# Coarser routing groups, a new row-scatter schedule, and later issue steps for the output scatters

A Trainium2 kernel in raw Bass, reviewed for correctness before it was run.

## The reference

~~~python
import numpy as np
import jax
import jax.numpy as jnp
def _softmax(x, axis=-1):
    return jax.nn.softmax(x, axis=axis)
def _gelu(x):
    return jax.nn.gelu(x, approximate=True)
def _silu(x):
    return jax.nn.silu(x)
def _sigmoid(x):
    return jax.nn.sigmoid(x)
def _layernorm(x, axis=-1, eps=1e-05):
    m = jnp.mean(x, axis=axis, keepdims=True)
    v = jnp.var(x, axis=axis, keepdims=True)
    return (x - m) / jnp.sqrt(v + eps)
def _scatter_add(tgt, idx, src, axis=0):
    return tgt.at[idx].add(src)
def _segment_sum(src, seg, n):
    return jax.ops.segment_sum(src, seg, n)
kernel_name = 'mk_flamingo_gated_d1_seqx_r8_3ce19a'
def setup_inputs(seed: int=0):
    np.random.seed(seed)
    _w = jnp.asarray
    def _rec_inputs():
        import jax
        import jax.numpy as jnp
        _rk = jax.random.key(seed)
        x = -0.0002928 + 1 * jax.random.normal(jax.random.fold_in(_rk, 1), (64, 64, 128), jnp.float32)
        _lenS = 64 - jax.random.randint(jax.random.fold_in(_rk, 7), (64,), 0, max(1, 64 // 4) + 1, jnp.int32)
        _lenS2 = 64 - jax.random.randint(jax.random.fold_in(_rk, 8), (64,), 0, max(1, 64 // 4) + 1, jnp.int32)
        _ctx_1024P = jax.random.normal(jax.random.fold_in(_rk, 11), (64, 16, 128), jnp.float32)
        _ctx_1024c = jax.random.dirichlet(jax.random.fold_in(_rk, 511), 0.3 * jnp.ones((16,), jnp.float32), (64, 64))
        _ctx_1024t = jnp.einsum('bsk,bkd->bsd', _ctx_1024c, _ctx_1024P)
        _ctx_1024t = _ctx_1024t * jax.lax.rsqrt(jnp.mean(jnp.square(_ctx_1024t)) + 1e-12) * 0.953939
        ctx_1024 = -1.39393e-06 + 0.999914 * (_ctx_1024t + 0.3 * jax.random.normal(jax.random.fold_in(_rk, 611), (64, 64, 128), jnp.float32))
        _validS = jnp.arange(64)[None, :] < _lenS[:, None]
        _validS2 = jnp.arange(64)[None, :] < _lenS2[:, None]
        _causal = jnp.tril(jnp.ones((64, 64), dtype=bool))
        mask_Bx1xS2_if1 = jnp.where(jnp.ones((64, 1, 64), dtype=bool), 1, 0).astype(jnp.int32)
        _g = jax.random.normal(jax.random.fold_in(_rk, 9001), (2, 1), jnp.float32)
        _g = jnp.sign(_g) * jnp.maximum(jnp.abs(_g), 1.0) + (_g == 0) * 1.0
        g_xattn = _g[0]
        g_ffn = _g[1]
        return (x, ctx_1024, mask_Bx1xS2_if1, g_xattn, g_ffn)
    x, ctx_1024, mask_Bx1xS2_if1, g_xattn, g_ffn = _rec_inputs()
    def _L0_xattn_setup():
        import math
        import jax, jax.numpy as jnp
        import numpy as np
        N_HEADS = 16
        NEG_INF = -1000000000.0
        def _rope(x):
            hd = x.shape[-1]
            S = x.shape[-2]
            half = hd // 2
            div_term = jnp.exp(jnp.arange(half, dtype=jnp.float32) * -(math.log(10000.0) / half))
            ang = jnp.arange(S, dtype=jnp.float32)[:, None] * div_term[None, :]
            cos, sin = (jnp.cos(ang), jnp.sin(ang))
            xr = x.reshape(x.shape[:-1] + (half, 2))
            xe, xo = (xr[..., 0], xr[..., 1])
            re = xe * cos - xo * sin
            im = xe * sin + xo * cos
            return jnp.stack([re, im], axis=-1).reshape(x.shape)
        key = jax.random.key(seed)
        ks = jax.random.split(key, 12)
        B, S, D = (2, 256, 128)
        std = 1.0 / math.sqrt(D)
        inp = {'query': jax.random.normal(ks[0], (B, S, D), jnp.float32), 'key': jax.random.normal(ks[1], (B, S, D), jnp.float32), 'value': jax.random.normal(ks[2], (B, S, D), jnp.float32), 'mask': jnp.ones((B, 1, S), jnp.int32), 'Wq': jax.random.normal(ks[3], (D, D), jnp.float32) * std, 'bq': jax.random.normal(ks[4], (D,), jnp.float32) * std, 'Wk': jax.random.normal(ks[5], (D, D), jnp.float32) * std, 'bk': jax.random.normal(ks[6], (D,), jnp.float32) * std, 'Wv': jax.random.normal(ks[7], (D, D), jnp.float32) * std, 'bv': jax.random.normal(ks[8], (D,), jnp.float32) * std, 'Wo': jax.random.normal(ks[9], (D, D), jnp.float32) * std, 'bo': jax.random.normal(ks[10], (D,), jnp.float32) * std}
        return inp
    _L0_xattn_all = _L0_xattn_setup()
    _L0_xattn_in = {k: v for k, v in _L0_xattn_all.items() if k in ('Wq', 'bq', 'Wk', 'bk', 'Wv', 'bv', 'Wo', 'bo')}
    del _L0_xattn_all
    def _L0_ffn_setup():
        import jax, jax.numpy as jnp
        import numpy as np
        B, S, D, F, E = (4, 256, 128, 512, 8)
        key = jax.random.key(seed)
        ks = jax.random.split(key, 7)
        s1 = 1.0 / np.sqrt(D)
        s2 = 1.0 / np.sqrt(F)
        x = jax.random.normal(ks[0], (B, S, D), dtype=jnp.float32)
        W1 = jax.random.uniform(ks[1], (E, D, F), jnp.float32, -s1, s1)
        b1 = jax.random.uniform(ks[2], (E, F), jnp.float32, -s1, s1)
        W2 = jax.random.uniform(ks[3], (E, F, D), jnp.float32, -s2, s2)
        b2 = jax.random.uniform(ks[4], (E, D), jnp.float32, -s2, s2)
        Wr = jax.random.uniform(ks[5], (D, E), jnp.float32, -s1, s1)
        br = jax.random.uniform(ks[6], (E,), jnp.float32, -s1, s1)
        return {'x': x, 'W1': W1, 'b1': b1, 'W2': W2, 'b2': b2, 'Wr': Wr, 'br': br}
    _L0_ffn_all = _L0_ffn_setup()
    _L0_ffn_in = {k: v for k, v in _L0_ffn_all.items() if k in ('W1', 'b1', 'W2', 'b2', 'Wr', 'br')}
    del _L0_ffn_all
    return {'x': x, 'ctx_1024': ctx_1024, 'mask_Bx1xS2_if1': mask_Bx1xS2_if1, 'g_xattn': g_xattn, 'g_ffn': g_ffn, 'L0_xattn_Wq': _L0_xattn_in['Wq'], 'L0_xattn_bq': _L0_xattn_in['bq'], 'L0_xattn_Wk': _L0_xattn_in['Wk'], 'L0_xattn_bk': _L0_xattn_in['bk'], 'L0_xattn_Wv': _L0_xattn_in['Wv'], 'L0_xattn_bv': _L0_xattn_in['bv'], 'L0_xattn_Wo': _L0_xattn_in['Wo'], 'L0_xattn_bo': _L0_xattn_in['bo'], 'L0_ffn_W1': _L0_ffn_in['W1'], 'L0_ffn_b1': _L0_ffn_in['b1'], 'L0_ffn_W2': _L0_ffn_in['W2'], 'L0_ffn_b2': _L0_ffn_in['b2'], 'L0_ffn_Wr': _L0_ffn_in['Wr'], 'L0_ffn_br': _L0_ffn_in['br']}
def reference(x, ctx_1024, mask_Bx1xS2_if1, g_xattn, g_ffn, L0_xattn_Wq, L0_xattn_bq, L0_xattn_Wk, L0_xattn_bk, L0_xattn_Wv, L0_xattn_bv, L0_xattn_Wo, L0_xattn_bo, L0_ffn_W1, L0_ffn_b1, L0_ffn_W2, L0_ffn_b2, L0_ffn_Wr, L0_ffn_br):
    import jax
    import jax.numpy as jnp
    def _L0_xattn_ref(query, key, value, mask, Wq, bq, Wk, bk, Wv, bv, Wo, bo):
        import math
        import jax, jax.numpy as jnp
        import numpy as np
        N_HEADS = 16
        NEG_INF = -1000000000.0
        def _rope(x):
            hd = x.shape[-1]
            S = x.shape[-2]
            half = hd // 2
            div_term = jnp.exp(jnp.arange(half, dtype=jnp.float32) * -(math.log(10000.0) / half))
            ang = jnp.arange(S, dtype=jnp.float32)[:, None] * div_term[None, :]
            cos, sin = (jnp.cos(ang), jnp.sin(ang))
            xr = x.reshape(x.shape[:-1] + (half, 2))
            xe, xo = (xr[..., 0], xr[..., 1])
            re = xe * cos - xo * sin
            im = xe * sin + xo * cos
            return jnp.stack([re, im], axis=-1).reshape(x.shape)
        B, S, D = query.shape
        H = N_HEADS
        hd = D // H
        def proj(x, W, b):
            return (x @ W.T + b).reshape(B, S, H, hd).transpose(0, 2, 1, 3)
        q = proj(query, Wq, bq)
        k = proj(key, Wk, bk)
        v = proj(value, Wv, bv)
        q = _rope(q)
        k = _rope(k)
        scores = jnp.einsum('bhqd,bhkd->bhqk', q, k) / math.sqrt(hd)
        m = mask[:, :, None, :]
        scores = jnp.where(m == 0, NEG_INF, scores)
        p_attn = jax.nn.softmax(scores, axis=-1)
        x = jnp.einsum('bhqk,bhkd->bhqd', p_attn, v)
        x = x.transpose(0, 2, 1, 3).reshape(B, S, D)
        return x @ Wo.T + bo
    def _L0_ffn_ref(x, W1, b1, W2, b2, Wr, br):
        import jax, jax.numpy as jnp
        import numpy as np
        B, S, D, F, E = (4, 256, 128, 512, 8)
        b, s, d = x.shape
        e = Wr.shape[1]
        logits = x @ Wr + br
        idx = jnp.argmax(logits, axis=-1)
        probs = jax.nn.softmax(logits, axis=-1)
        gates = jnp.take_along_axis(probs, idx[..., None], axis=-1)[..., 0]
        xf = x.reshape(-1, d)
        idxf = idx.reshape(-1)
        gf = gates.reshape(-1)
        out = jnp.zeros_like(xf)
        for ei in range(e):
            h = jax.nn.gelu(xf @ W1[ei] + b1[ei], approximate=False)
            y = h @ W2[ei] + b2[ei]
            mask = (idxf == ei).astype(xf.dtype)
            out = out + y * (gf * mask)[:, None]
        return out.reshape(b, s, d)
    x = x + jnp.tanh(g_xattn[0]) * _L0_xattn_ref(_layernorm(x, axis=-1), ctx_1024, ctx_1024, mask_Bx1xS2_if1, L0_xattn_Wq, L0_xattn_bq, L0_xattn_Wk, L0_xattn_bk, L0_xattn_Wv, L0_xattn_bv, L0_xattn_Wo, L0_xattn_bo)
    x = x + jnp.tanh(g_ffn[0]) * _L0_ffn_ref(_layernorm(x, axis=-1), L0_ffn_W1, L0_ffn_b1, L0_ffn_W2, L0_ffn_b2, L0_ffn_Wr, L0_ffn_br)
    return x
_drawn_inputs = setup_inputs
def setup_inputs(seed=0):
    import zlib
    import numpy as np
    out = dict(_drawn_inputs(seed))
    spreads = {}
    factors = {'L0_xattn_bq': 3.559,
     'L0_xattn_bk': 6.037,
     'L0_ffn_b1': 8.0,
     'L0_ffn_b2': 8.0,
     'L0_ffn_br': 4.38}
    for name, (base, spread) in spreads.items():
        noise = np.random.default_rng([zlib.crc32(name.encode()), seed]).standard_normal(out[name].shape)
        drawn = base * np.exp(spread * noise) if base else spread * noise
        out[name] = jnp.asarray(drawn.astype(out[name].dtype))
    for name, factor in factors.items():
        out[name] = (out[name] * factor).astype(out[name].dtype)
    return out
~~~

## The kernel before

This version passed the check below.

Parts that the change does not touch are left out, as marked.

~~~python
import math
from contextlib import ExitStack
import numpy as np
import concourse.bass as bass
from concourse import mybir
F32 = mybir.dt.float32
F16 = mybir.dt.float16
I32 = mybir.dt.int32
ALU = mybir.AluOpType
ACT = mybir.ActivationFunctionType
AX = mybir.AxisListType
PE_ENGINE, SP_ENGINE = mybir.EngineType.PE, mybir.EngineType.SP
P = 128
B, S, D = 64, 64, 128
H, HD = 16, 8
T = B * S // P
NE, FF = 8, 512
FC = FF // P
NS = T + NE - 1
NA = 4
STK = 32
ROW_MASK = 25
MASKED = -60000.0
SCALE = 1.0 / math.sqrt(HD)
EPS = 1e-5
OUT_OF_RANGE = 8192
RING = 4
GOT = 24
W_SCALE = 64.0
QX = D + NE
ROW = 144
R_LOGIT, R_MEAN, R_VAR, R_STD, R_GATE, R_ID = 128, 136, 137, 138, 139, 140
CAP = 33 * P
SORTED = NE * CAP + P
GRP = 4
CHUNKS = ((0, 4), (4, 8), (8, 16), (16, 24), (24, 32))
GROUPS = ((0, 4), (4, 10), (10, 16), (16, 22), (22, 28), (28, 32))
EARLY = 3
SPLIT = GROUPS[EARLY][1]
N1 = math.ceil((SPLIT * P - NE * (P - 1)) / P)
N2 = NS - N1
F0 = SPLIT + 13
STEPS = F0 + NS + 3
FRING = 16
C_ID, C_COS, C_SIN, C_IOTA, C_REV, C_POW, C_EPS, NCF = 0, 128, 136, 144, 184, 192, 193, 194
K_ID, K_TRI, K_ONE, K_EXP, K_SEL, K_BASE, NCH = 0, 128, 256, 384, 1408, 2432, 2440
def constants():
    f = np.zeros((P, NCF), np.float32)
    h = np.zeros((P, NCH), np.float16)
    r = np.arange(P)
    f[:, C_ID:C_ID + P] = np.eye(P)
    half = HD // 2
    div = np.exp(np.arange(half, dtype=np.float32) * np.float32(-(math.log(10000.0) / half)))
    ang = (np.arange(S, dtype=np.float32)[:, None] * div[None, :]).astype(np.float32)
    cos, sin = np.cos(ang.astype(np.float64)), np.sin(ang.astype(np.float64))
    c = np.repeat(cos, 2, axis=1)
    s = np.stack([-sin, sin], axis=-1).reshape(S, HD)
    f[:, C_COS:C_COS + HD] = np.tile(c, (P // S, 1))
    f[:, C_SIN:C_SIN + HD] = np.tile(s, (P // S, 1))
    f[:, C_IOTA:C_IOTA + NS] = np.arange(NS)[None, :]
    f[:, C_REV:C_REV + NE] = NE - np.arange(NE)[None, :]
    f[:, C_POW] = -0.5
    f[:, C_EPS] = EPS
    h[:, K_ID:K_ID + P] = np.eye(P)
    h[:, K_TRI:K_TRI + P] = r[:, None] < r[None, :]
    h[:, K_ONE:K_ONE + P] = 1
    e = h[:, K_EXP:K_EXP + NE * P].reshape(P, NE, P)
    for i in range(NE):
        e[i, i, :] = 1
        e[32 + i, i, :] = 1
    sel = h[:, K_SEL:K_SEL + 8 * P].reshape(P, 8, P)
    for j in range(8):
        for hh in range(2):
            sel[2 * j + hh, j, S * hh:S * hh + S] = -1
    h[:, K_BASE:K_BASE + NE] = (CAP // P) * np.arange(NE)[None, :]
    ids = (P * np.arange(T)[None, :] + r[:, None]).astype(np.int32)
    return f, h, ids
def wait(eng, sem, n):
    if n > 0:
        eng.wait_ge(sem, n)
def alone(eng, passed):
    eng.sem_inc(passed, 1)
def build(nc, x, ctx_t, mask, g_x, g_f, Wq, bq, Wk, bk, Wv, bv, Wo, bo, W1, W1r, W2, b2, Wr, br,
          x_t, WoN, const_f, const_h, const_i, rows, out):
    stack = ExitStack()
    with stack:
        def sb(name, shape, dt=F32):
            return stack.enter_context(nc.sbuf_tensor(name, shape, dt))
        def sem(name):
            return stack.enter_context(nc.semaphore(name))
        cf = sb("cf", [P, NCF])
        ch = sb("ch", [P, NCH], F16)
        ids = sb("ids", [P, T], I32)
        ident = cf[:, C_ID:C_ID + P]
        cos_t = cf[:, C_COS:C_COS + HD]
        sin_t = cf[:, C_SIN:C_SIN + HD]
        ident_h = ch[:, K_ID:K_ID + P]
        tri_h = ch[:, K_TRI:K_TRI + P]
        ones_h = ch[:, K_ONE:K_ONE + P]
        exp_h = ch[:, K_EXP:K_EXP + NE * P].rearrange("p (e n) -> p e n", e=NE)
        sel_h = ch[:, K_SEL:K_SEL + 8 * P].rearrange("p (j n) -> p j n", j=8)
        base_h = ch[:, K_BASE:K_BASE + NE]
        pick = exp_h[:, 0, :]
        avg = sb("avg", [P, P])
        wq_t = sb("wq_t", [P, D])
        wk_t = sb("wk_t", [P, D])
        wr_n = sb("wr_n", [P, NE])
        wqx = sb("wqx", [P, QX])
        wkv = sb("wkv", [P, 2 * D])
        id_wr = sb("id_wr", [P, QX])
        wo_t = sb("wo_t", [P, D])
        wo_n = sb("wo_n", [P, D])
        wo_x = sb("wo_x", [P, QX])
# ... lines 114 to 148 left out
        WIN = 2 * H * STK + 8
# ... lines 150 to 172 left out
        oh = sb("oh", [P, T, NE], F16)
        ohsum = sb("ohsum", [P, len(GROUPS) + 1, NE], F16)
        ohpart = sb("ohpart", [P, len(GROUPS), NE])
        place = sb("place", [P, T, NE])
        dest = sb("dest", [P, T])
# ... lines 178 to 187 left out
        jump = sb("jump", [P, 2, NE - 1])
        te_c = sb("te_c", [1, NS, NE - 1])
        off_c = sb("off_c", [1, NS, NE - 1])
        te_f = sb("te_f", [1, NS])
        te_i = sb("te_i", [1, NS], I32)
        first = sb("first", [1, NS])
        off_f = sb("off_f", [1, 2, NS])
        off_i = sb("off_i", [1, NS], I32)
        blank = sb("blank", [P, ROW])
        blank_i = blank[:, :].bitcast(I32)
# ... lines 198 to 203 left out
        ps = [stack.enter_context(nc.psum_tensor(f"ps{i}", [P, 1024], F32)) for i in range(4)]
# ... lines 205 to 208 left out
        ps_op = bank[4][:, P:P + QX]
        ps_rank = [bank[6 if g <= EARLY else 1][:, 136:136 + 8 * NE] for g in range(len(GROUPS))]
        ps_end = [bank[n][:, 208:208 + NE] for n in (6, 1)]
        ps_stk = bank[5].bitcast(F16)
        ps_mx = bank[5].bitcast(F16)[:, 0:P]
        ps_q = bank[6][:, 0:D]
        ps_lx = bank[6][:, D:QX]
        ps_qx = bank[6][:, 0:QX]
        ps_kv = bank[6][:, 2 * D:4 * D]
        ps_o = bank[7][:, 0:2 * P]
        ps_oT = bank[7][:, 2 * P:4 * P]
        s_wq, s_wkv, s_wr, s_const, s_cf, s_mk, s_qb, s_kb, s_vo, s_late, s_bld, s_ids = (sem(n) for n in (
            "wq_loaded", "wkv_loaded", "wr_loaded", "const16_loaded", "const32_loaded", "mask_loaded", "query_bias_loaded",
            "key_bias_loaded", "output_weights_loaded", "late_weights_loaded", "expert_biases_loaded", "ids_loaded"))
        s_x = [sem(f"x_loaded{c}") for c in range(len(CHUNKS))]
        s_xt = [sem(f"columns_loaded{c}") for c in range(len(CHUNKS))]
        s_w1ld = [sem(f"w1_loaded{i}") for i in range(2)]
        s_w2ld, s_w1c, s_w1hi, s_w1lo = (sem(n) for n in ("w2_loaded", "w1_last_row_taken_off", "w1_hi_made", "w1_lo_made"))
        (s_avg, s_kz, s_z0, s_z1, s_bq, s_mn, s_mb, s_means, s_wc, s_ks, s_tg, s_prep, s_c, s_cs, s_bh, s_idc,
         s_blank, s_oh0, s_wow) = (sem(n) for n in (
             "averager_made", "kbd_zeroed", "biases_zeroed", "stacks_zeroed", "key_bias_split", "mask_steps", "mask_made",
             "means_made", "weights_centred", "key_weights_scaled", "gates_ready", "setup_steps",
             "output_bias_made", "output_bias_split", "expert_biases_split", "ids_copied", "blank_rows_made",
             "count_base_ready", "output_router_scaled"))
        s_vz, s_v1, s_kz2, s_cz = sem("value_buffers_zeroed"), sem("value_ones_made"), sem("kbd_second_half_zeroed"), sem("output_bias_zeroed")
        s_wox, s_const2, s_idw, s_zb = sem("output_router_made"), sem("selectors_loaded"), sem("identity_copied"), sem("expert_biases_zeroed")
        kbd_ld = [sem(f"kbd_loaded{i}") for i in range(RING)]
        (bn_s, bn_a, rv1, rs1, qkv_done, qe_ev, lx_ev, k_ev, v_ev, rope1, rope2, rope_done, hi_done, lo_done, mrow,
         stk_done, kT_ev, qT_ev, s_done, mx_done, mxT_done, mxT_ev, st_done, p_rdy, pv_done, o_ev, oT_done, rden_done,
         on_done, onT_done, onT_ev, op_done, x2_done, bn2_s, bn2_a) = (sem(n) for n in (
             "stats", "mean_var", "var_eps", "rstd_made", "projected", "q_scaled", "router_part_copied", "k_copied", "v_copied",
             "rope_cos", "rope_sin", "rope_made", "hi_made", "lo_made", "mask_row_made", "stacks_transposed",
             "kT_copied", "qT_copied", "scores_made", "max_made", "max_transposed", "max_copied", "scoresT_made",
             "probs_made", "pv_made", "o_copied", "o_transposed", "rden_made", "o_normalised", "on_transposed", "on_copied",
             "attn_projected", "x2_made", "stats2", "mean_var2"))
        (g_var, g_std, g_step, g_dif, g_exp, g_oh, g_sum, g_rank, g_dest, g_gate, g_end, g_endi, g_off, g_te, g_read) = (
            sem(n) for n in (
                "route_var_eps", "route_rstd", "route_step", "route_differences", "route_exp", "route_onehot",
                "route_counted", "route_ranks", "route_places", "route_gates", "route_ends", "route_ends_copied",
                "tile_offsets", "tile_experts", "route_ranks_read"))
        r_logit, r_first, r_dest = (sem(n) for n in ("route_logit_steps", "route_first_steps", "route_place_steps"))
        g_sent = [sem("early_rows_scattered"), sem("late_rows_scattered")]
        g_fill = sem("blank_rows_stored")
        sp_passed, pool_passed, act_passed = sem("sp_passed"), sem("pool_passed"), sem("act_passed")
        f_z, f_T, f_hi, f_lo, f_h, f_gelu, f_y, f_fin = (sem(n) for n in (
            "ffn_normalised", "ffn_transposed", "ffn_hi", "ffn_lo", "ffn_hidden", "ffn_gelu", "ffn_y", "ffn_final"))
        f_got = [sem(f"ffn_pair_loaded{i}") for i in range(GOT // 2)]
        f_st = [sem(f"ffn_pair_scattered{i}") for i in range(FRING // 2)]
        ct_d = ctx_t.rearrange("d (t n) -> d t n", n=P)
        xt_d = x_t.rearrange("d (t n) -> d t n", n=P)
        x_d = x.rearrange("b s d -> (b s) d").rearrange("(t p) d -> p t d", p=P)
        out_d = out.rearrange("b s d -> (b s) d")
        vec = lambda a: a.rearrange("(o n) -> o n", o=1)
        def chunk_of(t):
            return next(c for c, (a, b) in enumerate(CHUNKS) if a <= t < b)
        def heads(a, first, n):
            return a[:, first:first + n * STK].rearrange("p (h r) -> p h r", r=STK)
        def q_stack(par):
            return heads(stk[:, par, :], 0, H)
        def k_stack(par):
            return heads(stk[:, par, :], H * STK + 8, H)
        def over_h(a, n):
            return a.rearrange("p (o d) -> p o d", o=1).broadcast_to([P, n, HD])
        def pipeline(step):
            for i in range(STEPS):
                step(i)
        def live(t):
            return 0 <= t < T
        def tile(u):
            return 0 <= u < NS
        def t_bank(u):
            return 6 if u < 4 else 6 + u % 2
        def y_bank(u):
            return 5 if u < 4 else (5, 0)[u % 2]
        def pair(u):
            return (u + N1 % 2) // 2
        def pair_count(u, ring):
            return 16 * sum(1 for v in range(NS) if pair(v) % ring == pair(u) % ring and pair(v) <= pair(u))
        def used(which, u):
            return max((v + 1 for v in range(u) if which(v) == which(u)), default=0)
        GROUP_AT = {b - 1 + 6: g for g, (a, b) in enumerate(GROUPS)}
        STATS_AT = {i: (4 + 2 * i, 5 + 2 * i) if i < 4 else (i + 8,) for i in range(T - 8)}
        RSTD_AT = {1: 1, 3: 2, 7: 3, 11: 4, 15: 5, 19: 6, 23: 7}
        SCATTER_AT = {**{i: 1 for i in (*range(14, 18), *range(20, 32))}, 32: 3, 33: 3, 38: 2, 39: 2, 40: 2, 42: 2, 43: 2}
        EXPERT_AT = {4 + 3 * e: e for e in range(NE)}
        block = stack.enter_context(nc.Block())
        @block.sync
        def _(sp):
            sp.dma_start(wq_t[:, :], Wq).then_inc(s_wq, 16)
            sp.dma_start(wr_n[:, :], Wr).then_inc(s_wr, 16)
            a, b = CHUNKS[0]
            sp.dma_start(x_all[:, a:b, 0:D], x_d[:, a:b, :]).then_inc(s_x[0], 16)
            sp.dma_start(wk_t[:, :], Wk).then_inc(s_wkv, 16)
            sp.dma_start(mask_i[:, :], mask).then_inc(s_mk, 16)
            sp.wait_ge(s_z0, 1)
            for r in (0, 32):
                sp.dma_start(bk_f[r:r + 1, :], vec(bk)).then_inc(s_kb, 16)
            sp.dma_start(bq_bc[:, :], vec(bq).partition_broadcast(P)).then_inc(s_qb, 16)
            sp.dma_start(ch[:, K_EXP + P:], const_h[:, K_EXP + P:]).then_inc(s_const2, 16)
            a, b = CHUNKS[1]
            sp.dma_start(x_all[:, a:b, 0:D], x_d[:, a:b, :]).then_inc(s_x[1], 16)
            sp.dma_start(wo_t[:, :], Wo).then_inc(s_vo, 16)
            sp.dma_start(wo_n[:, :], WoN).then_inc(s_vo, 16)
            sp.dma_start(bv_bc[:, :], vec(bv).partition_broadcast(P)).then_inc(s_vo, 16)
            sp.dma_start(bo_col[:, :], bo.rearrange("(p o) -> p o", o=1)).then_inc(s_vo, 16)
            sp.dma_start(gates[:, 0:1], vec(g_x).partition_broadcast(P)).then_inc(s_late, 16)
            sp.dma_start(gates[:, 1:2], vec(g_f).partition_broadcast(P)).then_inc(s_late, 16)
            sp.dma_start(br_bc[:, :], vec(br).partition_broadcast(P)).then_inc(s_late, 16)
            a, b = CHUNKS[2]
            sp.dma_start(x_all[:, a:b, 0:D], x_d[:, a:b, :]).then_inc(s_x[2], 16)
            def rows_of(c):
                a, b = CHUNKS[c]
                sp.dma_start(x_all[:, a:b, 0:D], x_d[:, a:b, :]).then_inc(s_x[c], 16)
            def columns_of(c):
                a, b = CHUNKS[c]
                sp.dma_start(xt_all[:, a:b, :], xt_d[:, a:b, :]).then_inc(s_xt[c], 16)
            def context_of(c):
                a, b = CHUNKS[c]
                sp.dma_start(ct_all[:, a:b, :], ct_d[:, a:b, :]).then_inc(s_xt[c], 16)
            def step(i):
                t = i - 1
                if live(t):
                    s, par = t % RING, t % 2
                    sp.wait_ge(kT_ev, t + 1)
                    alone(sp, sp_passed)
                    if t < RING:
                        sp.wait_ge(s_kz if t < 2 else s_kz2, 1)
                        alone(sp, sp_passed)
                    wait(sp, st_done, t - RING + 1)
                    alone(sp, sp_passed)
                    for g in range(4):
                        r = slice(STK * g, STK * g + STK)
                        sp.dma_start(kbd[r, s, g // 2, :, g % 2, :],
                                     kT[r, par, :, :].rearrange("p a (b k) -> p (a b) k", b=2)).then_inc(kbd_ld[s], 16)
                if i in (3, 9, 15):
                    columns_of(2 + (i - 3) // 6)
                if i in (5, 11, 17):
                    context_of(2 + (i - 5) // 6)
                if i in (6, 12):
                    rows_of(3 + (i - 6) // 6)
                if i == 2:
                    sp.dma_start(ids[:, :], const_i).then_inc(s_ids, 16)
                if i == 14:
                    sp.wait_ge(s_zb, 1)
                    alone(sp, sp_passed)
                    for r in (0, 32):
                        sp.dma_start(b2_f[r:r + NE, :], b2).then_inc(s_bld, 16)
                if i in EXPERT_AT:
                    e = EXPERT_AT[i]
                    wait(sp, s_w1lo, e - 1)
                    alone(sp, sp_passed)
                    sp.dma_start(w1_f[:, e % 2, :], W1[e, :, :]).then_inc(s_w1ld[e % 2], 16)
                    sp.dma_start(w1_r[:, e % 2, :], W1r[e, :, :]).then_inc(s_w1ld[e % 2], 16)
                    sp.dma_start(w2_f[:, e, :, :], W2[e, :, :].rearrange("(c p) d -> p c d", p=P)).then_inc(s_w2ld, 16)
            pipeline(step)
            def row_tile(t, slot, offset):
                wait(sp, f_fin, t - GOT + 1)
                alone(sp, sp_passed)
                if t >= GOT:
# ... lines 368 to 371 left out
            def row_tiles(a, b):
                for t in range(a, b):
                    if (t - a) % 8 == 0:
                        n = min(8, b - t)
                        offs = nc.values_load_multi_w_load_instructions(
                            off_i[0:1, t:t + n], engines=[SP_ENGINE], min_val=0, max_val=SORTED - P,
                            skip_runtime_bounds_check_because="a tile starts in the region of its expert or on the last blank rows")[1]
                    row_tile(t, t % GOT, offs[(t - a) % 8])
            sp.wait_ge(g_off, 1)
# ... lines 381 to 392 left out
            sp.wait_ge(g_off, 2)
            alone(sp, sp_passed)
            sp.wait_ge(g_sent[1], 16 * (T - SPLIT))
            alone(sp, sp_passed)
            sp.wait_ge(g_fill, 16 * NE)
            alone(sp, sp_passed)
            row_tiles(N1, NS)
        @block.gpsimd
        def _(pool):
            pool.memset(avg[:, :], 1.0 / P).then_inc(s_avg, 1)
            pool.memset(vx[:, :, :, :, :], 0.0).then_inc(s_vz, 1)
            pool.memset(kbd[:, 0:2, :, :, :, :], 0.0).then_inc(s_kz, 1)
            pool.wait_ge(s_cf, 16)
            def rstd_of(c):
                ts = slice(c * GRP, (c + 1) * GRP)
                pool.wait_ge(rv1, c + 1)
                pool.tensor_tensor(rstd[:, ts, :], rvar[:, ts, :],
                                   cf[:, C_POW:C_POW + 1].rearrange("p (o n) -> p o n", o=1).broadcast_to([P, GRP, 1]),
                                   ALU.pow).then_inc(rs1, 1)
            def rstd2_of(g):
                a, b = GROUPS[g]
                pool.wait_ge(g_var, g + 1)
                pool.tensor_tensor(x_all[:, a:b, R_STD:R_STD + 1], rvar2[:, a:b, :],
                                   cf[:, C_POW:C_POW + 1].rearrange("p (o n) -> p o n", o=1).broadcast_to([P, b - a, 1]),
                                   ALU.pow).then_inc(g_std, 1)
            rstd_of(0)
            sent = [0]
            def scatter():
                t = sent[0]
                g = next(n for n, (a, b) in enumerate(GROUPS) if a <= t < b)
                pool.wait_ge(g_dest, g + 1)
                pool.wait_ge(g_gate, g + 1)
                alone(pool, pool_passed)
                pool.indirect_dma_start(
                    out=rows, out_offset=bass.IndirectOffsetOnAxis(ap=dest_i[:, t:t + 1], axis=0),
                    in_=x_all[:, t, :], in_offset=None,
                    bounds_check=SORTED - 1, oob_is_err=False).then_inc(g_sent[t >= SPLIT], 16)
                sent[0] += 1
            def step(i):
                t = i - 1
                if live(t):
                    par = t % 2
                    pool.wait_ge(hi_done, 2 * t + 2)
                    wait(pool, stk_done, t - 1)
                    f = rot[:, par, :].rearrange("p (h d) -> p h d", d=HD)
                    win = heads(stk[:, par, :], 0, 2 * H)
                    pool.tensor_tensor(win[:, :, 16:24], f, win[:, :, 8:16], ALU.subtract).then_inc(lo_done, 1)
                if i - 1 in GROUP_AT:
                    rstd2_of(GROUP_AT[i - 1])
                for _ in range(SCATTER_AT.get(i, 0)):
                    scatter()
                t = i
                if live(t):
                    par = t % 2
                    pool.wait_ge(qe_ev, t + 1)
                    pool.wait_ge(k_ev, t + 1)
                    wait(pool, hi_done, 2 * t - 2)
                    wait(pool, lo_done, t - 1)
                    f = qk[:, par, :].rearrange("p (h d) -> p h d", d=HD)
                    swapped = qk[:, par, :].rearrange("p (c two) -> p c two", two=2)[:, :, ::-1]
                    sin_p = sin_t.rearrange("p (o c two) -> p o c two", o=1, two=2).broadcast_to([P, 2 * H, HD // 2, 2])
                    pool.tensor_tensor(rot[:, par, :].rearrange("p (h d) -> p h d", d=HD), f, over_h(cos_t, 2 * H),
                                       ALU.mult).then_inc(rope1, 1)
                    pool.tensor_tensor(rot_s[:, par, :].rearrange("p (h c two) -> p h c two", c=HD // 2, two=2),
                                       qk[:, par, :].rearrange("p (h c two) -> p h c two", c=HD // 2, two=2)[:, :, :, ::-1],
                                       sin_p, ALU.mult).then_inc(rope2, 1)
                    pool.wait_ge(rope2, t + 1)
                    pool.tensor_tensor(rot[:, par, :], rot[:, par, :], rot_s[:, par, :], ALU.add).then_inc(rope_done, 1)
                if i in RSTD_AT:
                    rstd_of(RSTD_AT[i])
                if i == 4:
                    pool.memset(blank[:, :], 0.0).then_inc(s_blank, 1)
                    pool.wait_ge(s_blank, 1)
                    pool.memset(blank_i[:, R_ID:R_ID + 1], OUT_OF_RANGE).then_inc(s_blank, 1)
                    pool.memset(x_all[:, :, R_ID:ROW], 0.0).then_inc(s_idc, 1)
                u = i - F0 - 3
                if tile(u):
                    pool.wait_ge(f_fin, u + 1)
                    alone(pool, pool_passed)
                    pool.indirect_dma_start(
                        out=out_d, out_offset=bass.IndirectOffsetOnAxis(ap=got_i[:, u % GOT, R_ID:R_ID + 1], axis=0),
                        in_=fin[:, u % FRING, :], in_offset=None,
                        bounds_check=B * S - 1, oob_is_err=False).then_inc(f_st[pair(u) % (FRING // 2)], 16)
            pipeline(step)
            for s in range(FRING // 2):
                pool.wait_ge(f_st[s], 16 * sum(1 for u in range(NS) if pair(u) % (FRING // 2) == s))
        @block.scalar
        def _(act):
            a, b = CHUNKS[0]
            act.dma_start(xt_all[:, a:b, :], xt_d[:, a:b, :]).then_inc(s_xt[0], 16)
            act.dma_start(ct_all[:, a:b, :], ct_d[:, a:b, :]).then_inc(s_xt[0], 16)
            act.dma_start(wkv[:, D:2 * D], Wv).then_inc(s_wkv, 16)
            act.dma_start(cf[:, :], const_f).then_inc(s_cf, 16)
            act.dma_start(ch[:, 0:K_EXP + P], const_h[:, 0:K_EXP + P]).then_inc(s_const, 16)
            a, b = CHUNKS[1]
            act.dma_start(xt_all[:, a:b, :], xt_d[:, a:b, :]).then_inc(s_xt[1], 16)
            act.dma_start(ct_all[:, a:b, :], ct_d[:, a:b, :]).then_inc(s_xt[1], 16)
            act.wait_ge(s_wkv, 32)
            act.activation(wkv[:, 0:D], wk_t[:, :], ACT.Copy, scale=W_SCALE).then_inc(s_ks, 1)
            def step(i):
                t = i - 4
                if live(t):
                    act.wait_ge(st_done, t + 1)
                    wait(act, pv_done, t - 1)
                    act.activation(pr[:, t % 2, :, :, :].rearrange("p j b q -> p (j b q)"), ps_st[:, :], ACT.Exp,
                                   scale=SCALE).then_inc(p_rdy, 1)
                t = i - 3
                if live(t):
                    act.wait_ge(mxT_done, t + 1)
                    wait(act, st_done, t - 1)
                    act.activation(mxT[:, t % 2, :], ps_mx, ACT.Copy).then_inc(mxT_ev, 1)
                u = i - F0
                if tile(u):
                    act.wait_ge(f_T, u + 1)
                    wait(act, f_h, u - 1)
                    act.activation(gT[:, u % 2, 0, :], bank[t_bank(u)][:, 0:P], ACT.Copy).then_inc(f_hi, 1)
                t = i
                if live(t):
                    par, s = t % 2, t % RING
                    act.wait_ge(qe_ev, t + 1)
                    act.activation(x_all[:, t, R_LOGIT:R_LOGIT + NE], ps_lx, ACT.Copy).then_inc(lx_ev, 1)
                    if t == 0:
                        act.wait_ge(s_mb, 2)
                    wait(act, rope2, t - 1)
                    act.activation(qk[:, par, D:2 * D], ps_kv[:, 0:D], ACT.Identity, scale=mask_s[:, t:t + 1]).then_inc(k_ev, 1)
                    if t == 0:
                        act.wait_ge(s_z1, 5)
                    wait(act, stk_done, t - 1)
                    act.activation(k_stack(par)[:, :, ROW_MASK], mask_b[:, t:t + 1].broadcast_to([P, H]), ACT.Copy
                                   ).then_inc(mrow, 1)
                if i == 3:
                    act.wait_ge(s_late, 48)
                    act.activation(tg[:, :], gates[:, :], ACT.Tanh).then_inc(s_tg, 1)
                if i - 2 in EXPERT_AT:
                    e = EXPERT_AT[i - 2]
                    act.wait_ge(s_w1c, e + 1)
                    act.activation(w1_h[:, e, :], w1_f[:, e % 2, :], ACT.Copy, scale=W_SCALE).then_inc(s_w1hi, 1)
                t = i - 1
                if live(t):
                    act.wait_ge(kT_ev, t + 1)
                    wait(act, st_done, t - RING + 1)
                    act.activation(qT[:, t % RING, :, :].rearrange("p a n -> p (a n)"), ps_stk[:, 0:NA * P], ACT.Copy
                                   ).then_inc(qT_ev, 1)
                t = i - 4
                if live(t):
                    act.wait_ge(pv_done, t + 1)
                    wait(act, oT_done, t - 1)
                    act.activation(oT[:, t % 2, :, :].rearrange("p a n -> p (a n)"), ps_o, ACT.Copy).then_inc(o_ev, 1)
                t = i - 5
                if live(t):
                    act.wait_ge(onT_done, t + 1)
                    wait(act, op_done, t - 1)
# ... lines 545 to 556 left out
                if i - 3 in GROUP_AT:
                    g = GROUP_AT[i - 3]
                    a, b = GROUPS[g]
                    act.wait_ge(g_dif, g + 1)
                    act.activation(lexp[:, a:b, :], ldif[:, a:b, :], ACT.Exp).then_inc(g_exp, 1)
                u = i - F0 - 1
                if tile(u):
                    act.wait_ge(f_h, u + 1)
                    wait(act, f_y, u - 1)
# ... lines 566 to 569 left out
        def _(pe):
# ... lines 571 to 575 left out
            def rank_of(g):
                a, b = GROUPS[g]
                n = b - a
                pe.wait_ge(g_oh, g + 1)
                pe.wait_ge(g_sum, g + 1)
                if g > EARLY:
                    pe.wait_ge(p_rdy, T)
                    pe.wait_ge(g_read, g)
# ... lines 584 to 589 left out
                mm = pe.matmul(o, ones_h, ohsum[:, g:g + 1, :].broadcast_to([P, n, NE]), start=False, stop=True)
                if g in (EARLY, len(GROUPS) - 1):
                    mm = pe.matmul(ps_end[g > EARLY], ones_h, ohsum[:, g + 1, :], start=True, stop=True)
                mm.then_inc(g_rank, 1)
            experts = {}
            def expert_numbers(u):
                if u in (0, N1):
                    a, b = (0, N1) if u < N1 else (N1, NS)
                    pe.wait_ge(g_te, 1 if u < N1 else 2)
                    regs = nc.values_load_multi_w_load_instructions(
# ... lines 600 to 643 left out
            def step(i):
                t = i
                if live(t):
# ... lines 647 to 656 left out
                    wait(pe, lx_ev, t)
                    if GROUP_AT.get(i - 4, len(GROUPS)) <= EARLY:
                        rank_of(GROUP_AT[i - 4])
                    pe.matmul(ps_qx, xt_all[:, t, :], wqx[:, :], start=True, stop=True)
# ... lines 661 to 677 left out
                if live(t):
# ... lines 679 to 688 left out
                    mm.then_inc(pv_done, 1)
                if GROUP_AT.get(i - 4, -1) > EARLY:
                    rank_of(GROUP_AT[i - 4])
                if tile(i - F0):
                    rows_transposed(i - F0)
                t = i - 5
                if live(t):
# ... lines 696 to 699 left out
                    pe.transpose(ps_onT, on[:, t % 2, :], ident).then_inc(onT_done, 1)
                if tile(i - F0 - 1):
                    first_layer(i - F0 - 1)
                t = i - 2
                if live(t):
# ... lines 705 to 739 left out
                if live(t):
                    pe.wait_ge(onT_ev, t + 1)
                    pe.matmul(ps_op, pick, c_h[:, :], start=True, stop=False)
                    pe.matmul(ps_op, onT[:, t % 2, :], wo_x[:, :], start=False, stop=True).then_inc(op_done, 1)
                if tile(i - F0 - 2):
                    second_layer(i - F0 - 2)
                t = i - 2
                if live(t):
# ... lines 748 to 758 left out
        def _(dve):
# ... lines 760 to 835 left out
            def over_e(a, n):
                return a.rearrange("p (t o) -> p t o", o=1).broadcast_to([P, n, NE])
            def over_t(a, n):
                return a.rearrange("p (o e) -> p o e", o=1).broadcast_to([P, n, NE])
            def group(g):
                a, b = GROUPS[g]
                return slice(a, b), b - a
            def route_var(g):
                ts, n = group(g)
                dve.wait_ge(bn2_a, GROUPS[g][1])
                dve.tensor_scalar(rvar2[:, ts, :], x_all[:, ts, R_VAR:R_VAR + 1], EPS, None, ALU.add).then_inc(g_var, 1)
            def route_scaled(g):
# ... lines 848 to 858 left out
            def route_max(g):
                ts, n = group(g)
                dve.wait_ge(r_logit, 3 * g + 2)
                dve.tensor_reduce(lmax[:, ts], logit[:, ts, :], AX.X, ALU.max).then_inc(r_logit, 1)
            def route_dif(g):
                ts, n = group(g)
# ... lines 865 to 872 left out
            def route_first(g):
                ts, n = group(g)
                dve.wait_ge(r_first, 3 * g + 1)
                dve.tensor_reduce(cmax[:, ts], cand[:, ts, :], AX.X, ALU.max).then_inc(r_first, 1)
            def route_onehot(g):
                ts, n = group(g)
# ... lines 879 to 889 left out
            def route_place(g):
                ts, n = group(g)
                dve.wait_ge(g_rank, g + 1)
                if g in (EARLY, len(GROUPS) - 1):
                    k = int(g > EARLY)
                    dve.tensor_copy(end_f[:, k, :], ps_end[k]).then_inc(g_end, 1)
                    if k == 1:
# ... lines 897 to 939 left out
            def og(a, n):
                return a.rearrange("p (o n) -> p o n", o=1).broadcast_to([1, n, NE - 1])
            def tile_tables(k):
                a, b = ((0, N1), (N1, NS))[k]
                n = b - a
                ts = slice(a, b)
# ... lines 946 to 958 left out
            def tiles_begun():
                then(dve.tensor_scalar(started[:, 0:NE], base[:, 0, 1, 4:4 + NE], float(N1), None, ALU.min))
                then(dve.tensor_tensor(done[:, :], started[:, 1:NE + 1], started[:, 0:NE], ALU.subtract))
                dve.tensor_scalar(room[:, :], done[:, 1:NE], float(P), float(CAP), ALU.mult, ALU.add)
                then(dve.tensor_scalar(first[:, N1:NS], cf[0:1, C_IOTA:C_IOTA + N2], done[0:1, 0:1], float(P), ALU.add, ALU.mult))
            def step(i):
                before, after, third = (GROUP_AT.get(i - n) for n in (2, 3, 4))
                u = i - F0
                if tile(u):
                    s = u % GOT
                    dve.wait_ge(f_got[pair(u) % (GOT // 2)], pair_count(u, GOT // 2))
                    wait(dve, f_T, u - 1)
                    dve.tensor_scalar(z[:, u % 2, 0:D - 1], got[:, s, 0:D - 1], got[:, s, R_MEAN:R_MEAN + 1],
                                      got[:, s, R_STD:R_STD + 1], ALU.subtract, ALU.mult).then_inc(f_z, 1)
                u = i - F0 - 1
                if tile(u):
                    dve.wait_ge(f_hi, u + 1)
                    wait(dve, f_h, u - 1)
# ... lines 977 to 1043 left out
                if live(t):
                    dve.wait_ge(s_done, t + 1)
                    wait(dve, mxT_done, t - 1)
                    dve.tensor_reduce(mx[:, t % 2, 0:H], ps_s[:, :].rearrange("p (h k) -> p h k", k=S), AX.X, ALU.max
                                      ).then_inc(mx_done, 1)
                if before is not None:
# ... lines 1050 to 1092 left out
                if third is not None:
                    route_gates(third)
                if i == F0 - 4:
                    tile_counts(0)
                if i == F0 - 3:
                    tile_tables(0)
                if i == F0 - 2:
                    tiles_begun()
                last = max(GROUP_AT) + 4
                if i == last:
                    tile_counts(1)
                if i == last + 1:
                    tile_tables(1)
                u = i - F0 - 3
                if tile(u):
                    s = u % FRING
                    dve.wait_ge(f_y, u + 1)
# ... lines 1110 to 1116 left out
_INS = ['x', 'ctx_1024', 'mask_Bx1xS2_if1', 'g_xattn', 'g_ffn', 'L0_xattn_Wq', 'L0_xattn_bq', 'L0_xattn_Wk',
        'L0_xattn_bk', 'L0_xattn_Wv', 'L0_xattn_bv', 'L0_xattn_Wo', 'L0_xattn_bo', 'W1_rows', 'W1_last_row',
        'L0_ffn_W2', 'L0_ffn_b2', 'L0_ffn_Wr', 'L0_ffn_br']
def kernel(**inputs):
# ... lines 1121 to 1134 left out
    for name in _INS + ["x_t", "WoN"] + list(tables):
        a = np.ascontiguousarray(laid[name] if name in laid else inputs[name])
        arrays[f"in_{name}"] = a
        args.append(nc.dram_tensor(f"in_{name}", a.shape, mybir.dt.from_np(a.dtype), kind="ExternalInput").ap())
    rows = nc.dram_tensor("rows", (SORTED, ROW), F32, kind="Internal").ap()
    out = nc.dram_tensor("out_0", (B, S, D), F32, kind="ExternalOutput").ap()
    build(nc, *args, rows, out)
    r = run_bass_kernel_spmd(nc, [arrays], core_ids=[0])
    return r.results[0]["out_0"]
~~~

## The change

The change cuts the 32 token tiles into five routing groups instead of six, with up to eight tiles per group, so the chain of small routing instructions on the Vector engine and the rank matmuls run fewer times. The early/late split stays at tile 22, so the first fifteen expert tiles still start at the same step. The row scatters on GpSimd are spread again to follow the new group ends. The output scatters are held until every row scatter has been issued, then leave up to two per step until they catch up, so waits for finished FFN tiles no longer stand in front of late routing rows.

~~~diff
--- before.py
+++ after.py
@@ -33,10 +33,10 @@
 CAP = 33 * P
 SORTED = NE * CAP + P
 GRP = 4
 CHUNKS = ((0, 4), (4, 8), (8, 16), (16, 24), (24, 32))
-GROUPS = ((0, 4), (4, 10), (10, 16), (16, 22), (22, 28), (28, 32))
-EARLY = 3
+GROUPS = ((0, 6), (6, 14), (14, 22), (22, 28), (28, 32))
+EARLY = 2
 SPLIT = GROUPS[EARLY][1]
 N1 = math.ceil((SPLIT * P - NE * (P - 1)) / P)
 N2 = NS - N1
 F0 = SPLIT + 13
@@ -283,14 +283,16 @@
         def pair(u):
             return (u + N1 % 2) // 2
         def pair_count(u, ring):
             return 16 * sum(1 for v in range(NS) if pair(v) % ring == pair(u) % ring and pair(v) <= pair(u))
+        def out_step(u):
+            return max(F0 + 3 + u, max(SCATTER_AT) + 1 + u // 2)
         def used(which, u):
             return max((v + 1 for v in range(u) if which(v) == which(u)), default=0)
         GROUP_AT = {b - 1 + 6: g for g, (a, b) in enumerate(GROUPS)}
         STATS_AT = {i: (4 + 2 * i, 5 + 2 * i) if i < 4 else (i + 8,) for i in range(T - 8)}
         RSTD_AT = {1: 1, 3: 2, 7: 3, 11: 4, 15: 5, 19: 6, 23: 7}
-        SCATTER_AT = {**{i: 1 for i in (*range(14, 18), *range(20, 32))}, 32: 3, 33: 3, 38: 2, 39: 2, 40: 2, 42: 2, 43: 2}
+        SCATTER_AT = {**{i: 1 for i in (16, 17, 18, 19, 21, 22, 24, 25, 26, 27, 29, 30, 31)}, 32: 4, 33: 5, 38: 3, 39: 3, 42: 4}
         EXPERT_AT = {4 + 3 * e: e for e in range(NE)}
         block = stack.enter_context(nc.Block())
         @block.sync
         def _(sp):
@@ -464,10 +466,11 @@
                     pool.memset(blank[:, :], 0.0).then_inc(s_blank, 1)
                     pool.wait_ge(s_blank, 1)
                     pool.memset(blank_i[:, R_ID:R_ID + 1], OUT_OF_RANGE).then_inc(s_blank, 1)
                     pool.memset(x_all[:, :, R_ID:ROW], 0.0).then_inc(s_idc, 1)
-                u = i - F0 - 3
-                if tile(u):
+                for u in range(NS):
+                    if out_step(u) != i:
+                        continue
                     pool.wait_ge(f_fin, u + 1)
                     alone(pool, pool_passed)
                     pool.indirect_dma_start(
                         out=out_d, out_offset=bass.IndirectOffsetOnAxis(ap=got_i[:, u % GOT, R_ID:R_ID + 1], axis=0),
~~~

## The check

The check is the build for the chip, then a run in the instruction-level simulator with its race detector on. The run must end, and the outputs must be finite and agree with the reference within bounds. The ways it can end:

A. it passes
B. a data race: two accesses to the same memory (SBUF, PSUM or DRAM) that nothing orders, a PSUM bank conflict among them
C. a semaphore race: a wait that different increments can meet, or an increment or clear that is not ordered with a wait and can change what the wait sees
D. deadlock or hang: instructions wait on each other for ever, whether the build finds the cycle, the simulator stops, or the run times out
E. NaN or inf turns up in an output or on the way
F. wrong values: finite, but they differ from the reference by more than the check allows
G. a read of memory that was never written or still holds another tile's data, or an access out of bounds
H. the build refuses the kernel: no space, an operand or instruction that the hardware rules do not allow, or a check of the builder such as low-precision accumulation
I. the chip stops the program with an error

## The review, before the run

**Derived constants.** With `EARLY = 2`, `SPLIT` is still 22, so `N1` = ceil((2816−1016)/128) = 15, `N2` = 24, `F0` = 35 and `STEPS` = 77, all as before. `GROUP_AT` becomes {11:0, 19:1, 27:2, 33:3, 37:4}. The last early group and both late groups keep their old steps. Tile counts made at `F0 - 4` and at `max(GROUP_AT) + 4` = 41 therefore still meet the group they follow.

**Row scatter count.** Thirteen single steps, then 4 and 5, give 22 = `SPLIT`. Then 3+3+4 give 32. `g_sent[0]` receives 22×16 and `g_sent[1]` 10×16, which matches `sp.wait_ge(g_sent[1], 16 * (T - SPLIT))`.

**Scatter against its group.** The old schedule first scattered a group at `GROUP_AT` + 5.
- Group 0 (t 0–5) starts at step 16 = 11+5.
- Group 1 (t 6–13) starts at step 24 = 19+5.
- Group 2 starts at t=14. Step 32 sends t 13–16, and 32 = 27+5.
- Group 3 (t 22–27) goes at 38 and 39; group 4 goes at 42 = 37+5.

No scatter precedes its producer's step. Each still waits `g_dest` and `g_gate` at g+1, so a misplacement could only stall, and none forms a cycle.

**Output scatters.** `out_step(u)` = max(38+u, 43+u//2). It puts u=0,1 at 43, 2,3 at 44, and so on to 8,9 at 47, then u=10 at 48 and one per step to u=38 at 76 = `STEPS - 1`. All 39 are emitted once, in ascending u. Each keeps `pool.wait_ge(f_fin, u + 1)`.

**Deadlock.** GpSimd needs DVE step 41 (group 4 places) before its step 42. By then DVE has finished only u≤3, so the 16-slot `fin` ring is not full. DVE reuses a `fin` slot from u=16, step 54. The scatter of u=0 needs only `f_fin` ≥ 1, available since step 38. SP reloads `got` slot 0 at t=24, which needs u=0 finished and scattered. Late rows no longer sit behind an output wait. No cycle is found.

**Semaphores for `f_st`.** Issue order, pair numbering and totals are unchanged. The neighbours u=1,2 share a pair semaphore, and `pair_count` waits for the whole pair. The Trainium skill's page on DMA says only a full count means all data landed; whole-pair thresholds respect this. Reuse of a ring entry is still gated through `f_fin`; the hidden DVE wait there is untouched.

**Rank PSUM.** The widest group is now 8 tiles, so ranks need 8×8 = 64 columns. `ps_rank` is `136:136 + 8 * NE`, or 136–199. That is clear of `ps_qx` (0–135), `ps_end` (208–215) and `ps_kv` (256–511), and stays inside one bank. The Trainium skill's PSUM page says a starting matmul clears the written bits of the whole bank; the visible bank 6 projection matmul is a single start/stop, so no open sum is lost.

**Rank reuse.** Early groups are 8 steps apart instead of 6, so an old rank is read even longer before being overwritten. Rank steps 15, 23 and 31 have the same parity as the old 13, 19, 25 and 31. Late groups are now g=3,4 and still use bank 1, with `pe.wait_ge(p_rdy, T)` and `pe.wait_ge(g_read, g)`.

**Group-sized buffers.** `oh`, `place` and `dest` span T. `logit`, `cand`, `lmax`, `ldif` and `lexp` are sliced by global tile index. `ohsum` and `ohpart` are sized from `len(GROUPS)`. Visible thresholds such as `3 * g + 2` scale with g.

**`x_all` rows.** GpSimd writes `R_STD` at `GROUP_AT` + 1, well before the scatter, and the place and gate waits remain.

**Numerics.** Counts stay small integers (33·7+32 at most), exact in fp16. Ranks follow token order whatever the grouping, so destinations do not change.

**Least trust.** The elided body of `rank_of` and the elided PE waits that keep bank 6 writes apart from the DVE rank read. Both would have to contain a literal tied to six groups or six tiles to break. Everything visible in `rank_of` is formulaic in g and n.

Chances: A 0.90, B 0.03, C 0.015, D 0.025, E 0.003, F 0.012, G 0.005, H 0.008, I 0.002.

Forecast: A

## The result

The version failed with a semaphore race.

~~~text
SemaphoreRace: Pool (I-1467) increments semaphore 238:ffn_pair_scattered0 from 16 to 32 and is not ordered after SP (I-665)'s wait for it >= 16, which can be met by Pool (I-1392) (incremented it to 16) and also by this update: on hardware the wait may pass after either.
~~~

## The repair

A later version passed the same check. Against the failing version:

~~~diff
--- before.py
+++ after.py
@@ -19,35 +19,35 @@
 NS = T + NE - 1
 NA = 4
 STK = 32
 ROW_MASK = 25
 MASKED = -60000.0
 SCALE = 1.0 / math.sqrt(HD)
 EPS = 1e-5
 OUT_OF_RANGE = 8192
 RING = 4
-GOT = 24
+GOT = 20
 W_SCALE = 64.0
 QX = D + NE
 ROW = 144
 R_LOGIT, R_MEAN, R_VAR, R_STD, R_GATE, R_ID = 128, 136, 137, 138, 139, 140
 CAP = 33 * P
 SORTED = NE * CAP + P
 GRP = 4
 CHUNKS = ((0, 4), (4, 8), (8, 16), (16, 24), (24, 32))
 GROUPS = ((0, 6), (6, 14), (14, 22), (22, 28), (28, 32))
 EARLY = 2
 SPLIT = GROUPS[EARLY][1]
 N1 = math.ceil((SPLIT * P - NE * (P - 1)) / P)
 N2 = NS - N1
 F0 = SPLIT + 13
 STEPS = F0 + NS + 3
-FRING = 16
+FRING = 20
 C_ID, C_COS, C_SIN, C_IOTA, C_REV, C_POW, C_EPS, NCF = 0, 128, 136, 144, 184, 192, 193, 194
 K_ID, K_TRI, K_ONE, K_EXP, K_SEL, K_BASE, NCH = 0, 128, 256, 384, 1408, 2432, 2440
 def constants():
     f = np.zeros((P, NCF), np.float32)
     h = np.zeros((P, NCH), np.float16)
     r = np.arange(P)
     f[:, C_ID:C_ID + P] = np.eye(P)
     half = HD // 2
     div = np.exp(np.arange(half, dtype=np.float32) * np.float32(-(math.log(10000.0) / half)))
~~~

## Which parts matter

Each of these was run through the same check:

- only the part of the repair at lines 28 to 28 (from `GOT = 24`) of the failing version: failed with a semaphore race, as before
- only the part of the repair at lines 44 to 44 (from `FRING = 16`) of the failing version: failed with a semaphore race, as before

## Why

**Who shares the semaphore.** `N1` is 15, so `pair(u)` is `(u + 1) // 2`. With `FRING = 16` there are eight semaphores `f_st`. Index 0 serves pairs 0, 8 and 16, which are u=0, then u=15 and 16, then u=31 and 32. Pair 0 has a single member, so `pair_count(0, 8)` is 16. The update from 0 to 16 is the scatter of u=0, and the update from 16 to 32 is the scatter of u=15.

**Who waits.** SP fills ring slot `t % GOT`, and `if t >= GOT:` first holds at t=24, which takes the slot of u=0. The body is left out, but the message shows SP waiting for this semaphore at 16, the count for u=0.

**What is missing.** Pool issues u=15 after `pool.wait_ge(f_fin, u + 1)`. DVE reaches that final in step 53, after the `z` of u=18, which needs SP's loads only up to t=18. So u=15 does not depend on SP having passed its wait at t=24. It also does not depend on u=0 being complete, because slot 15 of `fin` is used for the first time. Either scatter's increments can therefore help to reach 16. A full pair p ≥ 1 appears to escape: the first tile of pair p+8 reuses a `fin` slot of pair p, and DVE should wait for that pair first (those lines are left out).

**Why the change exposed it.** The rings and counts are the same in the version that passed. On this semaphore, what moved is u=0. It stood at step 38, ahead of the row scatters of steps 39, 40, 42 and 43. SP's `sp.wait_ge(g_sent[1], 16 * (T - SPLIT))` then came after later work of the same Pool queue, so the semaphore was probably known to be at 16 before t=24. `out_step(0)` is max(38, 43) = 43, after the last row scatter at 42. That cover is gone, and SP's wait becomes the only thing tying it to u=0. This is an inference: it supposes that the checker orders Pool's scatters within their queue, which no run isolates. The new groups leave `SPLIT`, `N1` and `F0` alone and appear to matter only through `SCATTER_AT`; reverting only `out_step` was not run.

**The repair.** At these values both lines are needed.
- With both at 20, SP's wait for u=0 stands at t=20, and the next user of `f_st[0]` is pair 10, u=19 and 20. DVE's `f_got` wait for u=19 counts 16 × 3 = 48 and so includes the load of t=20, which SP issues after its wait. The chain is SP's wait, load 20, `z` of u=19, `f_fin`, then the scatter of u=19.
- With only `GOT = 20`, the rival is still u=15, whose final follows loads up to 18, while the wait stands at t=20. It fails.
- With only `FRING = 20`, the rival is u=19, whose final in step 57 follows loads up to 22, while the wait stands at t=24. It fails.

For pair 0, and with `N1` odd and `FRING` even, this counting gives the condition `GOT` at most `FRING + 2`; no other values were run. The repair cures the race, since the second increment now depends on the wait having passed; it does not merely hide it. The delayed output scatters and the groups stay as they were. The evidence does not show whether more waits would have been reported after this one.

## On a chip

Yes in principle: the Trainium skill's page on DMA says that with two DMAs in flight on one semaphore, a wait can pass on the later one's early engine completions. SP could then reload slot 0 of `got` while the scatter of u=0 is unfinished; whether that does harm depends on whether its offsets in that slot have already been read, which is not shown. With fourteen scatters issued between the two it would seldom happen in practice, an inference from the code that was not run.

## The review in hindsight

The miss is in the `f_st` paragraph: "Issue order, pair numbering and totals are unchanged", followed by "whole-pair thresholds respect this". It assumed that a threshold equal to a whole pair's total can be met only by that pair. That needs the next pair on the same semaphore to increment either after the wait has passed or after this pair's own scatters are known to be complete, and this was never worked out.

The example chosen, u=1 and 2, is a full pair. Computing `pair(0)` shows that pair 0 has one member, so its threshold is 16, and u=15 adds the next 16 to the same semaphore with no `fin` slot to reuse.

The review had the other pieces in its deadlock paragraph: slot reuse from u=16, and SP's reload at t=24 needing u=0. Comparing t=24 with the loads that u=15 depends on, at most t=18 by `u = i - F0` and `u = i - F0 - 3`, would have exposed the gap.

It also treated unchanged issue order among the output scatters as enough. The order that changed is between them and the row scatters that SP waits for through `g_sent[1]`, visible in `max(SCATTER_AT) + 1`.

## What to carry to other kernels

When one semaphore serves several ring entries, find for each wait the next increment on that semaphore, and name the chain that makes that increment come after the wait, or after the increments that the wait is meant for are complete. Check the first and last entries separately, since a short pair or a first use of a slot may lack the wait that protects the others. When two rings of different depth share such counts, compare the depths with numbers. When instructions are moved within a queue, look for waits that were safe only because of the old order.
